# A change to a kernel

A Trainium2 kernel in raw Bass. Each change is traced through the code before it is run; then its result is given, and at the end why.

## The reference

~~~python
import numpy as np
import jax
import jax.numpy as jnp
def _softmax(x, axis=-1):
    return jax.nn.softmax(x, axis=axis)
def _gelu(x):
    return jax.nn.gelu(x, approximate=True)
def _silu(x):
    return jax.nn.silu(x)
def _sigmoid(x):
    return jax.nn.sigmoid(x)
def _layernorm(x, axis=-1, eps=1e-05):
    m = jnp.mean(x, axis=axis, keepdims=True)
    v = jnp.var(x, axis=axis, keepdims=True)
    return (x - m) / jnp.sqrt(v + eps)
def _scatter_add(tgt, idx, src, axis=0):
    return tgt.at[idx].add(src)
def _segment_sum(src, seg, n):
    return jax.ops.segment_sum(src, seg, n)
kernel_name = 'mk_adaln_d1_jaxref_r8_2eb056'
def setup_inputs(seed: int=0):
    np.random.seed(seed)
    _w = jnp.asarray
    def _L0_attn_setup():
        import math
        import jax, jax.numpy as jnp
        import numpy as np
        D_MODEL = 128
        N_HEADS = 16
        D_K = D_MODEL // N_HEADS
        D_C = 32
        B, S = (2, 256)
        key = jax.random.key(seed)
        ks = jax.random.split(key, 7)
        sd = lambda fan_in: 1.0 / math.sqrt(fan_in)
        return {'x': jax.random.normal(ks[0], (B, S, D_MODEL), dtype=jnp.float32), 'W_dq': jax.random.uniform(ks[1], (D_MODEL, D_C), minval=-sd(D_MODEL), maxval=sd(D_MODEL), dtype=jnp.float32), 'W_uq': jax.random.uniform(ks[2], (D_C, N_HEADS * D_K), minval=-sd(D_C), maxval=sd(D_C), dtype=jnp.float32), 'W_dkv': jax.random.uniform(ks[3], (D_MODEL, D_C), minval=-sd(D_MODEL), maxval=sd(D_MODEL), dtype=jnp.float32), 'W_uk': jax.random.uniform(ks[4], (D_C, N_HEADS * D_K), minval=-sd(D_C), maxval=sd(D_C), dtype=jnp.float32), 'W_uv': jax.random.uniform(ks[5], (D_C, N_HEADS * D_K), minval=-sd(D_C), maxval=sd(D_C), dtype=jnp.float32), 'W_o': jax.random.uniform(ks[6], (N_HEADS * D_K, D_MODEL), minval=-sd(N_HEADS * D_K), maxval=sd(N_HEADS * D_K), dtype=jnp.float32)}
    _L0_attn_in = _L0_attn_setup()
    def _L0_ffn_setup():
        import jax, jax.numpy as jnp
        import numpy as np
        B, T, C = (2, 64, 128)
        I = 512
        E = 8
        K = 2
        key = jax.random.key(seed)
        ks = jax.random.split(key, 8)
        s = 0.02
        return {'x': jax.random.normal(ks[0], (B, T, C), jnp.float32), 'Wr1': jax.random.normal(ks[1], (C, C // 4), jnp.float32) * s, 'br1': jnp.zeros((C // 4,), jnp.float32), 'Wr2': jax.random.normal(ks[2], (C // 4, E), jnp.float32) * s, 'br2': jnp.zeros((E,), jnp.float32), 'Ws1': jax.random.normal(ks[3], (C, I), jnp.float32) * s, 'bs1': jnp.zeros((I,), jnp.float32), 'Ws2': jax.random.normal(ks[4], (I, C), jnp.float32) * s, 'bs2': jnp.zeros((C,), jnp.float32), 'We1': jax.random.normal(ks[5], (E, C, I), jnp.float32) * s, 'be1': jnp.zeros((E, I), jnp.float32), 'We2': jax.random.normal(ks[6], (E, I, C), jnp.float32) * s, 'be2': jnp.zeros((E, C), jnp.float32)}
    _L0_ffn_in = _L0_ffn_setup()
    _L0_c = _w((lambda *s: np.random.randn(*s).astype(np.float32) * 0.05)(2, 128))
    _L0_wmod = _w((lambda *s: np.random.randn(*s).astype(np.float32) * 0.05)(128, 6 * 128) * 128 ** (-0.5))
    _d = {'L0_attn_x': _L0_attn_in['x'], 'L0_attn_W_dq': _L0_attn_in['W_dq'], 'L0_attn_W_uq': _L0_attn_in['W_uq'], 'L0_attn_W_dkv': _L0_attn_in['W_dkv'], 'L0_attn_W_uk': _L0_attn_in['W_uk'], 'L0_attn_W_uv': _L0_attn_in['W_uv'], 'L0_attn_W_o': _L0_attn_in['W_o'], 'L0_ffn_Wr1': _L0_ffn_in['Wr1'], 'L0_ffn_br1': _L0_ffn_in['br1'], 'L0_ffn_Wr2': _L0_ffn_in['Wr2'], 'L0_ffn_br2': _L0_ffn_in['br2'], 'L0_ffn_Ws1': _L0_ffn_in['Ws1'], 'L0_ffn_bs1': _L0_ffn_in['bs1'], 'L0_ffn_Ws2': _L0_ffn_in['Ws2'], 'L0_ffn_bs2': _L0_ffn_in['bs2'], 'L0_ffn_We1': _L0_ffn_in['We1'], 'L0_ffn_be1': _L0_ffn_in['be1'], 'L0_ffn_We2': _L0_ffn_in['We2'], 'L0_ffn_be2': _L0_ffn_in['be2'], 'L0_c': _L0_c, 'L0_wmod': _L0_wmod}
    _x0 = _d['L0_attn_x']
    _d['L0_attn_x'] = jax.random.normal(jax.random.fold_in(jax.random.key(seed), 1), (2, 1024, 128), dtype=_x0.dtype)
    del _x0
    return _d
def reference(L0_attn_x, L0_attn_W_dq, L0_attn_W_uq, L0_attn_W_dkv, L0_attn_W_uk, L0_attn_W_uv, L0_attn_W_o, L0_ffn_Wr1, L0_ffn_br1, L0_ffn_Wr2, L0_ffn_br2, L0_ffn_Ws1, L0_ffn_bs1, L0_ffn_Ws2, L0_ffn_bs2, L0_ffn_We1, L0_ffn_be1, L0_ffn_We2, L0_ffn_be2, L0_c, L0_wmod):
    def _L0_attn_ref(x, W_dq, W_uq, W_dkv, W_uk, W_uv, W_o):
        import math
        import jax, jax.numpy as jnp
        import numpy as np
        D_MODEL = 128
        N_HEADS = 16
        D_K = D_MODEL // N_HEADS
        D_C = 32
        B, S = (2, 256)
        Bx, Sx, _ = x.shape
        c_q = x @ W_dq
        Q = (c_q @ W_uq).reshape(Bx, Sx, N_HEADS, D_K)
        c_kv = x @ W_dkv
        K = (c_kv @ W_uk).reshape(Bx, Sx, N_HEADS, D_K)
        V = (c_kv @ W_uv).reshape(Bx, Sx, N_HEADS, D_K)
        scores = jnp.einsum('bqhd,bkhd->bhqk', Q, K) / math.sqrt(D_K)
        causal = jnp.tril(jnp.ones((Sx, Sx), dtype=bool))
        scores = jnp.where(causal, scores, -jnp.inf)
        attn = jax.nn.softmax(scores, axis=-1)
        out = jnp.einsum('bhqk,bkhd->bqhd', attn, V).reshape(Bx, Sx, N_HEADS * D_K)
        return out @ W_o
    def _L0_ffn_ref(x, Wr1, br1, Wr2, br2, Ws1, bs1, Ws2, bs2, We1, be1, We2, be2):
        import jax, jax.numpy as jnp
        import numpy as np
        B, T, C = (2, 64, 128)
        I = 512
        E = 8
        K = 2
        Bb, Tt, Cc = x.shape
        xf = x.reshape(-1, Cc)
        logits = jax.nn.relu(xf @ Wr1 + br1) @ Wr2 + br2
        gates = jax.nn.softmax(logits, axis=-1)
        tg, ti = jax.lax.top_k(gates, K)
        tg = jax.nn.softmax(tg / K, axis=-1)
        out = jax.nn.silu(xf @ Ws1 + bs1) @ Ws2 + bs2
        for e in range(E):
            h = jax.nn.silu(xf @ We1[e] + be1[e]) @ We2[e] + be2[e]
            w = jnp.sum(tg * (ti == e), axis=-1)
            out = out + w[:, None] * h
        return out.reshape(Bb, Tt, Cc)
    x = L0_attn_x
    mod = (_silu(L0_c) @ L0_wmod).reshape(L0_c.shape[0], 6, 1, -1)
    sa, ca, ga, sb, cb, gb = (mod[:, 0], mod[:, 1], mod[:, 2], mod[:, 3], mod[:, 4], mod[:, 5])
    ga = (2 * (ga >= 0) - 1) * jnp.maximum(jnp.abs(ga), 0.25)
    gb = (2 * (gb >= 0) - 1) * jnp.maximum(jnp.abs(gb), 0.25)
    h = _layernorm(x, axis=-1) * (1 + ca) + sa
    x = x + ga * _L0_attn_ref(h, L0_attn_W_dq, L0_attn_W_uq, L0_attn_W_dkv, L0_attn_W_uk, L0_attn_W_uv, L0_attn_W_o)
    h = _layernorm(x, axis=-1) * (1 + cb) + sb
    x = x + gb * _L0_ffn_ref(h, L0_ffn_Wr1, L0_ffn_br1, L0_ffn_Wr2, L0_ffn_br2, L0_ffn_Ws1, L0_ffn_bs1, L0_ffn_Ws2, L0_ffn_bs2, L0_ffn_We1, L0_ffn_be1, L0_ffn_We2, L0_ffn_be2)
    return x
_drawn_inputs = setup_inputs
def setup_inputs(seed=0):
    import zlib
    import numpy as np
    out = dict(_drawn_inputs(seed))
    spreads = {'L0_ffn_br1': (0.0, 2.0),
     'L0_ffn_br2': (0.0, 2.0),
     'L0_ffn_bs1': (0.0, 2.0),
     'L0_ffn_bs2': (0.0, 2.0),
     'L0_ffn_be1': (0.0, 2.0),
     'L0_ffn_be2': (0.0, 2.0)}
    factors = {'L0_attn_W_dq': 8.0,
     'L0_attn_W_uq': 8.0,
     'L0_attn_W_dkv': 8.0,
     'L0_attn_W_uk': 8.0,
     'L0_attn_W_uv': 8.0,
     'L0_attn_W_o': 8.0,
     'L0_ffn_Wr1': 31.125,
     'L0_ffn_Wr2': 15.67,
     'L0_ffn_Ws1': 26.184,
     'L0_ffn_Ws2': 17.798,
     'L0_ffn_We1': 25.163,
     'L0_ffn_We2': 18.665}
    for name, (base, spread) in spreads.items():
        noise = np.random.default_rng([zlib.crc32(name.encode()), seed]).standard_normal(out[name].shape)
        drawn = base * np.exp(spread * noise) if base else spread * noise
        out[name] = jnp.asarray(drawn.astype(out[name].dtype))
    for name, factor in factors.items():
        out[name] = (out[name] * factor).astype(out[name].dtype)
    return out
~~~

## The kernel

This version passes the check below. Parts that the changes do not touch are left out, as marked.

~~~python
from contextlib import ExitStack
import concourse.bass as bass
from concourse import mybir
ALU = mybir.AluOpType
ACT = mybir.ActivationFunctionType
AX_X = mybir.AxisListType.X
F32 = mybir.dt.float32
BF16 = mybir.dt.bfloat16
U32 = mybir.dt.uint32
I32 = mybir.dt.int32
P = 128
LOWEST = -3.0e38
ONES2 = 1.0019378662109375
EPS = 1e-5
HQ = 4
DK = 8
VW = 32
CROSS = 72
HALF = 512
# ... lines 20 to 40 left out
MAXU = max_units()
SCORE = score_units()
NM = len(MAXU)
NU = len(SCORE)
# ... lines 45 to 55 left out
OUT = 3
BETWEEN = {(0, 7): [("xturn", 2, 0)], (0, 10): [("xturn", 3, 0), ("proj", 4, 0), ("proj", 5, 0)],
           (0, 14): [("proj", 6, 0)], (0, 18): [("proj", 7, 0)], (0, 23): [("val", 2, 0)], (0, 28): [("val", 3, 0)],
           (2, 3): [("mod", 0, 0)], (2, 9): [("gates", 0, 0)]}
LATE = {(3, 10): ("rowmod", 0, 0),
# ... lines 61 to 67 stand in the diff
    order = []
    maxes = [(t, k) for t in range(tasks) for k in range(NM)]
    turns = []
    outs = []
    group = 0
    def turn_due():
        for x in turns:
            x[0] -= 1
        while turns and turns[0][0] <= 0:
            order.append(("turn", *turns.pop(0)[1]))
# ... lines 78 to 85 left out
    for _ in range(AHEAD):
        next_max()
    for g in range(tasks * NU):
# ... lines 89 to 91 left out
        for _ in range(3 if g < CATCH_UP else 1):
            next_max()
        while group < tasks * NG:
# ... lines 95 to 97 left out
            for k in range(group % NG, group % NG + pair):
                order.append(("weigh", group // NG, k))
                if k in LAST_GROUP:
                    outs.append((g + OUT, (group // NG, LAST_GROUP.index(k))))
            group += pair
        while outs and outs[0][0] <= g:
            order.append(("out", *outs.pop(0)[1]))
    while group < tasks * NG:
        order.append(("weigh", group // NG, group % NG))
# ... lines 107 to 115 stand in the diff
    assert (B, S, C) == (2, 1024, 128)
    NT = B * S // P
    NE = we1.shape[0]
    FF = ws1.shape[1]
    NF = FF // P
    NQ = 16 // HQ
    T = B * NQ
    ORDER = attention_order(T)
# ... lines 124 to 129 left out
    RING = 3
# ... lines 131 to 143 left out
    with ExitStack() as ctx:
        def sb(name, shape, dt):
            return ctx.enter_context(nc.sbuf_tensor(name, shape, dt))
        def sem(name):
            return ctx.enter_context(nc.semaphore(name))
        sc = ctx.enter_context(nc.psum_tensor("sc", [P, RING, 512], F32))
        mx = ctx.enter_context(nc.psum_tensor("mx", [P, RING, 512], F32))
        oacc = ctx.enter_context(nc.psum_tensor("oacc", [P, 2, 512], F32))
        aux = mx[:, 1:3, :]
        bank = [sc[:, 0, :], sc[:, 1, :], sc[:, 2, :], mx[:, 0, :]]
        x_sb = sb("x_sb", [P, NT, C], F32)
# ... lines 155 to 161 left out
        wr1_sb = sb("wr1_sb", [P, 32], F32)
        br1_sb = sb("br1_sb", [32, 1], F32)
# ... lines 164 to 166 left out
        ident = sb("ident", [P, P], F32)
        identb = sb("identb", [P, P], BF16)
        after = sb("after", [P, HQ, P], BF16)
# ... lines 170 to 176 left out
        wog = sb("wog", [P, B, C], F32)
# ... lines 178 to 187 left out
        parts = sb("parts", [P, 2, 3, NT * P], BF16)
# ... lines 189 to 197 left out
        osb = sb("osb", [P, 2, 512], F32)
        r1 = osb
        rden = sb("rden", [P, 2, 4, HQ], F32)
        attn = sb("attn", [P, NT, C], F32)
# ... lines 202 to 206 left out
        aT = [hT[:, 1024:1536], hT[:, 1536:2048], hT[:, 1536:2048], osb[:, 0, :]]
# ... lines 208 to 227 left out
        h2T = hT
        r1T = free[0:33, 8192:8192 + 2 * NT * P].bitcast(F32)
        rowm = free[:, 4096:4096 + 4 * B * C].bitcast(F32).rearrange("p (k b c) -> p k b c", k=2, b=B)
        lg = sb("lg", [P, NT, NE], F32)
# ... lines 232 to 255 left out
        before = spare[:, 0, 128:128 + NE * NE].rearrange("p (a e) -> p a e", e=NE)
# ... lines 257 to 277 left out
        kd = nc.dram_tensor("k_parts", [B, 3, DK, NH, S], BF16, kind="Internal").ap()
        qd = nc.dram_tensor("q_parts", [B, 2, 3, DK, NH, HALF], BF16, kind="Internal").ap()
# ... lines 280 to 302 left out
        QK = [(b, kq, half) for b in range(B) for half in range(2) for kq in range(2)]
# ... lines 304 to 308 left out
        def freed(x):
            return (s["act_free"] if x in ON_ACT else s["aux_free"], FREED[x])
# ... lines 311 to 313 left out
        def _(sp):
            xv = x.rearrange("b (n p) c -> p (b n) c", p=P)
            def load_x(g):
                sp.dma_start(x_sb[:, 4 * g:4 * g + 4, :], xv[:, 4 * g:4 * g + 4, :]).then_inc(x_in[g], 16)
            load_x(0)
            for dst, src in ((wd_sb[:, 0, :], wdqT), (wd_sb[:, 1, :], wdkvT), (wu_sb[:, 0, :], wuq),
                             (wu_sb[:, 1, :], wuk), (wu_sb[:, 2, :], wuv)):
                sp.dma_start(dst, src).then_inc(s["wq_in"], 16)
            for g in range(1, 4):
                load_x(g)
            sp.dma_start(wo_sb[:, :], wo).then_inc(s["wo_in"], 16)
            sp.wait_ge(s["ones_ready"], 1)
            for r3 in range(3):
                sp.dma_start(S3[CROSS:CROSS + 3, r3, 0, :].rearrange("r (m n) -> r m n", n=HALF),
                             ones3.unsqueeze(1).broadcast_to([3, HQ * S // HALF, HALF])).then_inc(s["ones_out"], 16)
            def store_first(half):
                cols = slice(HALF * half, HALF * half + HALF)
                for kq in range(2):
                    for part in range(3):
                        sp.wait_ge((s["hi_ready"], s["mid_ready"], s["lo_ready"])[part], done(0, kq, half))
                        dst = qd[0, half, part, :, 0:HQ, :] if kq else kd[0, part, :, 0:HQ, cols]
                        sp.dma_start(dst.rearrange("d h n -> h d n"),
                                     parts[0:HQ * DK, kq, part, cols]).then_inc(s[("k_out", "q_out")[kq]], 16)
            def store_parts(b):
                h0 = 0 if b else HQ
                for part in range(3):
                    sp.wait_ge((s["hi_ready"], s["mid_ready"], s["lo_ready"])[part], done(b, 0, 1))
                    sp.dma_start(kd[b, part, :, h0:NH, :].rearrange("d h n -> h d n"),
                                 parts[DK * h0:P, 0, part, b * S:(b + 1) * S]).then_inc(parts_out[b], 16)
                for part in range(3):
                    sp.wait_ge((s["hi_ready"], s["mid_ready"], s["lo_ready"])[part], done(b, 1, 1))
                    for c in range(2):
                        cols = slice(b * S + HALF * c, b * S + HALF * c + HALF)
                        sp.dma_start(qd[b, c, part, :, h0:NH, :].rearrange("d h n -> h d n"),
                                     parts[DK * h0:P, 1, part, cols]).then_inc(parts_out[b], 16)
            def load_k(t, cols, sem):
# ... lines 350 to 354 left out
            def load_q(t, c, sem):
                r3, b, u = place_of(t)
                for a in range(3):
                    src = qd[b, c, a, :, HQ * u:HQ * u + HQ, :].rearrange("d h n -> d (h n)")
                    sp.dma_start(S3[24 * a:24 * a + 24, r3, 1, QW * c:QW * c + QW],
                                 src.unsqueeze(0).broadcast_to([3, DK, QW])).then_inc(sem, 16)
            def load(t):
                r3, b, _ = place_of(t)
# ... lines 363 to 368 left out
            def neg_rows(t, c):
                r3, _, _ = place_of(t)
                sp.wait_ge(*freed(("turn", t, c)))
# ... lines 372 to 374 left out
            for dst, src in ((wr1_sb[:, :], wr1), (br1_sb[:, :], br1), (wr2_sb[0:32, :], wr2),
# ... lines 376 to 378 left out
                sp.dma_start(dst, src).then_inc(s["w2_in"], 16)
# ... lines 380 to 403 left out
            sp.wait_ge(s["score_ready"], NU * (T - 1))
# ... lines 405 to 422 left out
        def _(pool):
            link = [0]
            def chained(ins):
                link[0] += 1
                ins.then_inc(s["chain_p"], 1)
                pool.wait_ge(s["chain_p"], link[0])
# ... lines 429 to 431 left out
            pool.tensor_copy(identb[:, :], ident[:, :]).then_inc(s["const_ready"], 1)
            chained(pool.memset(after[:, :, :], 0.0))
            pool.affine_select(out=after[:, :, :], in_=after[:, :, :], compare_op=ALU.is_ge, fill=LOWEST,
                               base=0, pattern=[[0, HQ], [1, P]], channel_multiplier=-1).then_inc(s["const_ready"], 1)
            chained(pool.memset(later[:, :], 0.0))
            pool.affine_select(out=later[:, HALF - P:HALF], in_=later[:, HALF - P:HALF], compare_op=ALU.is_ge,
                               fill=LOWEST, base=0, pattern=[[-1, P]], channel_multiplier=1).then_inc(s["const_ready"], 1)
# ... lines 439 to 444 left out
            def low(n, r):
                b, kq, half = QK[n]
                cols = slice(b * S + 512 * half, b * S + 512 * half + 512)
# ... lines 448 to 451 left out
            def residue(n):
                b, kq, half = QK[n]
                cols = slice(b * S + 512 * half, b * S + 512 * half + 512)
                pool.wait_ge(*freed(("proj", n, 0)))
# ... lines 456 to 490 left out
            def values(t):
                _, b, u = place_of(t)
                if b == 0:
                    pool.wait_ge(s["v_done"], 2)
                else:
                    pool.wait_ge(*freed(("val", 3, 0)))
# ... lines 497 to 499 left out
                pool.tensor_copy(vb[:, t % 2, :, :, 0:DK],
                                 src.rearrange("p j (h d) -> p j h d", h=HQ)).then_inc(s["vb_ready"], 1)
            def second_rstd(g):
                ns = slice(4 * g, 4 * g + 4)
                pool.wait_ge(s["var2_ready"], g + 1)
                chained(pool.tensor_scalar(rst[:, ns].bitcast(I32), var[:, ns].bitcast(I32), -0.5, float(0x5F3759DF),
                                           ALU.mult, ALU.add))
                for _ in range(3):
                    chained(pool.tensor_tensor(nwt[:, ns], rst[:, ns], rst[:, ns], ALU.mult))
                    chained(pool.tensor_tensor(nwt[:, ns], nwt[:, ns], var[:, ns], ALU.mult))
                    chained(pool.tensor_scalar(nwt[:, ns], nwt[:, ns], -0.5, 1.5, ALU.mult, ALU.add))
                    chained(pool.tensor_tensor(rst[:, ns], rst[:, ns], nwt[:, ns], ALU.mult))
                for n in range(4 * g, 4 * g + 4):
                    pool.tensor_scalar(xn[:, n, :], x_sb[:, n, :], mv[:, n, 0:1], rst[:, n:n + 1], ALU.subtract,
                                       ALU.mult).then_inc(s["xn2_ready"], 1)
            def hidden_rows(g):
# ... lines 516 to 520 left out
                pool.tensor_tensor(rows[:, tiles, :], rows[:, tiles, :],
                                   rowm[:, 0, g // 2:g // 2 + 1, :].broadcast_to([P, 4, C]),
                                   ALU.add).then_inc(s["h2_ready"], 1)
# ... lines 524 to 526 left out
            for kind, t, k in ORDER:
# ... lines 528 to 532 left out
                elif kind == "proj":
                    split.append((t, 0))
                elif kind == "rowmod":
                    pool.wait_ge(parts_out[1], 16 * 9)
                    pool.wait_ge(s["neg3_ready"], turned_rows)
                    chained(pool.memset(r1T[32:33, :], 1.0))
# ... lines 539 to 545 stand in the diff
                        if step == NORM_AT:
                            second_rstd(g)
                            hidden_rows(g)
                    norms = [(g, step + 1) for g, step in norms if step < NORM_AT]
                    for n, step in split:
# ... lines 551 to 575 left out
        def _(act):
# ... lines 577 to 592 left out
            def hi(n):
                b, kq, half = QK[n]
                if n < 4:
                    act.wait_ge(s["qk_ready"], n + 1)
                else:
                    act.wait_ge(*freed(("proj", n, 0)))
                act.activation(parts[:, kq, 0, b * S + 512 * half:b * S + 512 * half + 512],
                               qk_bank[n % 3] if n < 4 else raw[n % 4], ACT.Copy).then_inc(s["hi_ready"], 1)
            def mid(n):
                b, kq, half = QK[n]
# ... lines 603 to 606 left out
                act.activation(parts[:, kq, 1, b * S + 512 * half:b * S + 512 * half + 512], r1[:, n % 2, :] if n < 4 else raw[n % 4],
                               ACT.Copy).then_inc(s["mid_ready"], 1)
            def v_out(g):
                act.wait_ge(s["v_ready"], g + 1)
                act.activation(
                    valt[:, 4 * g:4 * g + 4, :], bank[g].rearrange("p (n c) -> p n c", n=4),
                    ACT.Copy).then_inc(s["v_done"], 1)
# ... lines 614 to 636 left out
            def exps(t, k):
                c, j, h, n, q0, w, _ = SCORE[k]
# ... lines 639 to 643 left out
                src = sc[:, g % RING, 0:n * w].rearrange("p (h n) -> p h n", h=n)
                at = q0 - HALF * c
                act.activation(pr[:, group % NBUF, h:h + n, at:at + w], src, ACT.Exp,
                               scale=float(DK) ** -0.5).then_inc(s["exp_done"], 1)
            def o_out(t, c):
# ... lines 649 to 655 stand in the diff
            def value_out(g, a):
# ... lines 657 to 669 stand in the diff
                act.wait_ge(s["aux_ready"], a + 1)
                act.wait_ge(s["pad_ready"], 1)
                act.activation(r1T[0:32, 512 * g:512 * g + 512], mx[0:32, a % RING, :], ACT.Relu,
                               bias=br1_sb[:, 0:1]).then_inc(s["act_free"], 1)
            shared_bias = b1_sb[:, NF * NE:NF * NE + NF]
# ... lines 675 to 679 left out
            weighed = []
            split = []
            for kind, t, k in ORDER:
                if kind == "score":
# ... lines 684 to 690 left out
                    if weighed and weighed[0][0] <= NU * t + k:
                        o_out(*weighed.pop(0)[1])
                    at = NU * t + k
                elif kind == "proj":
                    raw_out(t, PLACE[kind, t, k])
                    split.append((t, 0))
                elif kind == "val":
                    value_out(t, PLACE[kind, t, k])
                elif kind == "weigh" and k in LAST_GROUP:
# ... lines 700 to 717 stand in the diff
            def wt_out(g):
                act.wait_ge(s["wt_ready"], g + 1)
                act.activation(wT[:, 512 * g:512 * g + 512], bank[3][0:NE + 1, :], ACT.Copy
                               ).then_inc(s["wT_ready"], 1)
# ... lines 722 to 724 left out
            act.activation(tiledp.rearrange("p k n a i -> p (k n a i)"), tiled.rearrange("p k n a i -> p (k n a i)"), ACT.Copy,
# ... lines 726 to 744 left out
            def y_copy(i):
# ... lines 746 to 748 left out
                act.activation(yst[:, i % ROWS, :], oacc[:, i % 2, 0:P], ACT.Copy).then_inc(s["y_done"], 1)
# ... lines 750 to 765 left out
        def _(dve):
            link = [0]
            def chained(ins):
                link[0] += 1
                ins.then_inc(s["chain_v"], 1)
                dve.wait_ge(s["chain_v"], link[0])
# ... lines 772 to 781 left out
            def aggregate(ns, done):
# ... lines 783 to 789 left out
                dve.tensor_tensor(var[:, ns[0]:ns[-1] + 1], mv[:, ns[0]:ns[-1] + 1, 1], eps[:, ns[0]:ns[-1] + 1],
                                  ALU.add).then_inc(done, 1)
# ... lines 792 to 794 left out
            def residue(n):
                b, kq, half = QK[n]
# ... lines 797 to 811 left out
            dve.tensor_scalar(scl[:, 0, :], modT[:, 1, :], 1.0, None, ALU.add).then_inc(s["mod_done"], 1)
# ... lines 813 to 829 left out
            def mod_out(a):
                dve.wait_ge(s["aux_ready"], a + 1)
                chained(dve.tensor_copy(modT[:, 2:6, :], mx[:, a % RING, 0:4 * B].rearrange("p (j b) -> p j b", b=B)))
                dve.tensor_scalar(scl[:, 1, :], modT[:, 4, :], 1.0, None, ALU.add).then_inc(s["aux_free"], 1)
# ... lines 834 to 836 left out
            def gates_out(a):
                dve.wait_ge(s["lo_ready"], 8)
                dve.wait_ge(s["aux_ready"], a + 1)
# ... lines 840 to 843 left out
                dve.scalar_tensor_tensor(out=gB[:, :, :, :], in0=gabs, scalar=0.25, in1=gsgn,
                                         op0=ALU.max, op1=ALU.mult).then_inc(s["aux_free"], 1)
                dve.wait_ge(*freed(("gates", 0, 0)))
# ... lines 847 to 850 left out
            def rowmod_out(a):
                dve.wait_ge(parts_out[1], 16 * 9)
                dve.wait_ge(s["aux_ready"], a + 1)
                mod = mx[:, a % RING, :].rearrange("p (k b c) -> p k b c", k=2, b=B)
                dve.tensor_copy(rowm[:, 0], mod[:, 0])
                dve.tensor_scalar(rowm[:, 1], mod[:, 1], 1.0, None, ALU.add).then_inc(s["aux_free"], 1)
                dve.wait_ge(*freed(("rowmod", 0, 0)))
                dve.sem_inc(s["rowm_ready"], 1)
# ... lines 859 to 871 stand in the diff
            def second_var(g):
                ns = slice(4 * g, 4 * g + 4)
                for n in range(4 * g, 4 * g + 4):
                    ins = dve.bn_aggr(mv[:, n, :], stats[:, n, :])
                chained(ins)
                dve.tensor_tensor(var[:, ns], mv[:, ns, 1], eps[:, ns], ALU.add).then_inc(s["var2_ready"], 1)
            def second_rstd(g):
                ns = slice(4 * g, 4 * g + 4)
                dve.wait_ge(s["var2_ready"], g + 1)
                chained(dve.tensor_scalar(rst[:, ns].bitcast(I32), var[:, ns].bitcast(I32), -0.5, float(0x5F3759DF),
                                          ALU.mult, ALU.add))
                for _ in range(3):
                    chained(dve.scalar_tensor_tensor(out=nwt[:, ns], in0=rst[:, ns], scalar=-0.5, in1=rst[:, ns],
                                                     op0=ALU.mult, op1=ALU.mult))
                    chained(dve.tensor_tensor(nwt[:, ns], nwt[:, ns], var[:, ns], ALU.mult))
                    chained(dve.scalar_tensor_tensor(out=rst[:, ns], in0=nwt[:, ns], scalar=1.5, in1=rst[:, ns],
                                                     op0=ALU.add, op1=ALU.mult))
                for n in range(4 * g, 4 * g + 4):
                    normalise(n, s["xn2_ready"])
            def hidden_turned(g, a):
# ... lines 892 to 909 stand in the diff
                for n in range(4 * g + 2 * part, 4 * g + 2 * part + 2):
                    ins = dve.max_index(topi[:, n, :], top[:, n, :], lg[:, n, :])
                chained(ins)
            def max_unit(t, k, a):
                c, i, h, n, _, w, diagonal, place = MAXU[k]
                dve.wait_ge(s["aux_ready"], a + 1)
                if diagonal:
                    d = DIAGONAL.index((t, k))
                    if d >= 2:
                        dve.wait_ge(*freed(("max", *DIAGONAL[d - 2])))
# ... lines 920 to 926 left out
                ins.then_inc(s["aux_free"], 1)
            def maxima(t, c):
                dve.wait_ge(*freed(("max", t, LAST_MAX[c])))
# ... lines 930 to 932 left out
                                  negate=True).then_inc(s["negm_ready"], 1)
            def neg_out(t, c, a):
                dve.wait_ge(s["aux_ready"], a + 1)
                if t >= 1:
# ... lines 937 to 949 stand in the diff
            bests = []
            for a, (kind, t, k) in enumerate(AUX):
                if (kind, t, k) in ON_ACT:
                    continue
# ... lines 954 to 973 left out
                elif kind == "gates":
                    gates_out(a)
                elif kind == "rowmod":
                    rowmod_out(a)
# ... lines 978 to 986 stand in the diff
                        second_var(t)
                        second_rstd(t)
# ... lines 989 to 1003 stand in the diff
            chained(dve.tensor_tensor(sel, iota8[:, :].unsqueeze(1).unsqueeze(1).broadcast_to([P, 2, NT, NE]),
                                      topf.rearrange("p n k -> p k n").unsqueeze(3).broadcast_to([P, 2, NT, NE]),
                                      ALU.is_equal))
            dve.tensor_tensor(chosen[:, NE:].rearrange("p (n e) -> p n e", e=NE), sel[:, 0], sel[:, 1],
                              ALU.add).then_inc(s["chosen_ready"], 1)
            chained(dve.tensor_tensor(gt[:, :, :], lg[:, :, :], top[:, :, 0:1].broadcast_to([P, NT, NE]), ALU.subtract))
# ... lines 1010 to 1064 left out
            def bias_out(c):
                tiles = slice(4 * c, 4 * c + 4)
                part = spare[:, c, :].rearrange("p (n c) -> p n c", n=4)
# ... lines 1068 to 1079 left out
            dve.scalar_tensor_tensor(out=goal[:, :], in0=slot[:, :], scalar=-1.0, in1=unused[:, :],
                                     op0=ALU.add, op1=ALU.add).then_inc(s["goal_ready"], 1)
# ... lines 1082 to 1084 left out
            dve.scalar_tensor_tensor(out=pg[:, :, 1], in0=tw[:, :, 1], scalar=-1.0, in1=gsm[:, :],
                                     op0=ALU.add, op1=ALU.mult).then_inc(s["gs_ready"], 1)
            tile_experts()
            def weigh_experts():
# ... lines 1089 to 1093 left out
                dve.tensor_tensor(wgt[:, :, 0:NE], wsel[:, 0], wsel[:, 1], ALU.add).then_inc(s["wgt_ready"], 1)
# ... lines 1095 to 1137 left out
            for g in range(4):
# ... lines 1139 to 1146 left out
                dve.tensor_tensor(yout[:, tiles, :], yk[:, tiles, 0, :], acc[:, tiles, :], ALU.add).then_inc(s["y_ready"], 1)
        @block.tensor
        def _(pe):
# ... lines 1150 to 1168 left out
            def project_to(dst, n):
                b, kq, half = QK[n]
# ... lines 1171 to 1192 left out
            def ring_free(a):
                pe.wait_ge(*freed(AUX[a - RING]))
            def project_late(n, a):
                pe.wait_ge(s["hT_ready"], QK[n][2] + 3)
                ring_free(a)
                project_to(mx[:, a % RING, :], n).then_inc(s["aux_ready"], 1)
            def values_late(g, a):
                pe.wait_ge(s["hT_ready"], g + 1)
                ring_free(a)
                values_to(mx[:, a % RING, :], g).then_inc(s["aux_ready"], 1)
            def mod_late(a):
# ... lines 1204 to 1208 left out
                ins.then_inc(s["aux_ready"], 1)
            def gates_late(a):
# ... lines 1211 to 1216 left out
                ins.then_inc(s["aux_ready"], 1)
            def max_scores(t, k, a):
                c, i, h0, n, k0, w, diagonal, _ = MAXU[k]
                r3, _, _ = place_of(t)
# ... lines 1221 to 1227 left out
                dst = mx[:, a % RING, :]
# ... lines 1229 to 1234 left out
                ins.then_inc(s["aux_ready"], 1)
            def turn_max(t, c, a):
                pe.wait_ge(s["neg3_ready"], 2 * t + c + 1)
                ring_free(a)
                pe.transpose(mx[0:3 * HQ * 4, a % RING, 0:64].bitcast(BF16),
                             neg3[:, c, :, :].rearrange("p a c -> p (a c)"), identb[:, :]).then_inc(s["aux_ready"], 1)
            def score_unit(t, k):
                c, j, h0, n, q0, w, diagonal = SCORE[k]
                r3, _, _ = place_of(t)
                g = NU * t + k
                if g >= RING:
                    pe.wait_ge(s["exp_done"], g - RING + 1)
# ... lines 1247 to 1252 left out
                dst = sc[:, g % RING, :]
# ... lines 1254 to 1263 left out
            def weigh(t, k):
                c, j = GROUPS[k]
                at = max(HALF * c, P * j) - HALF * c
# ... lines 1267 to 1270 left out
                if j == 0 and t >= 1:
                    pe.wait_ge(s["o_done"], 2 * t + c - 1)
                for h in range(HQ):
                    ins = pe.matmul(oacc[VW * h:VW * h + VW, c, at:HALF], vb[:, t % 2, j, h, :],
                                    pr[:, group % NBUF, h, at:HALF], start=(j == 0), stop=(j == 4 * c + 3))
                ins.then_inc(s["pv_done"], 1)
            def turn_out(t, c, a):
                pe.wait_ge(s["o_done"], 2 * t + c + 1)
                ring_free(a)
# ... lines 1280 to 1285 stand in the diff
                    for b in range(B):
# ... lines 1287 to 1325 stand in the diff
            def up_part(c, f, dst):
                return pe.matmul(dst, sh_up[:, P * f:P * f + P], h2T[:, 512 * c:512 * c + 512], start=True, stop=True)
            def up(c, fs):
                for f in fs:
# ... lines 1330 to 1332 left out
            def down_main(c, i, dst):
# ... lines 1334 to 1358 left out
                down_main(c, i, bank[3])
                ins = down_bias(c, i, bank[3], False)
                if i == 3:
                    ins.then_inc(s["shared_dn"], 1)
# ... lines 1363 to 1368 stand in the diff
                a = PLACE.get((kind, t, k))
                if kind == "max":
                    max_scores(t, k, a)
                    if t == 0 and k < AHEAD:
                        fill(sc[:, 2, :], 2)
# ... lines 1374 to 1385 left out
                elif kind == "score":
                    score_unit(t, k)
                    if t == 0 and k < CATCH_UP:
                        fill(oacc[:, 1, :], 1)
                elif kind == "weigh":
# ... lines 1391 to 1415 stand in the diff
            pe.wait_ge(s["chosen_ready"], 1)
            pe.wait_ge(s["act_free"], len(BY_ACT))
            pe.wait_ge(s["aux_free"], len(BY_DVE))
            pfx = aux[:, 1, 0:(NT + 1) * NE]
# ... lines 1420 to 1463 left out
            def turn_rows(i):
# ... lines 1465 to 1467 left out
                pe.transpose(aux[:, i % 2, 0:P], xrow[:, i % FREE, :], ident[:, :]).then_inc(s["xt_ready"], 1)
# ... lines 1469 to 1506 left out
def kernel(**inputs):
# ... lines 1508 to 1513 left out
    NE, F = a["ffn_be1"].shape
# ... lines 1515 to 1532 left out
~~~

## The check

Each version is built for the chip and then run in the instruction-level simulator with its race detector on. The run must end, and the outputs must be finite and agree with the reference within bounds. A version can fail by a data race, a semaphore race, a deadlock, NaN or inf, wrong values, a read of memory that it has not written, or a refusal by the build. The simulator fills memory that was never written with NaN and refuses most reads of bytes that still belong to an earlier tile.

## Change 1, to the kernel above

~~~diff
--- before.py
+++ after.py
@@ -61,7 +61,7 @@
         (4, 3): ("at", 0, 0), (4, 7): ("wo", 0, 0), (4, 23): ("x2t", 0, 0), (4, 27): ("rt", 0, 0), (4, 31): ("lg", 0, 0),
         (5, 3): ("at", 1, 0), (5, 7): ("wo", 1, 0), (5, 23): ("x2t", 1, 0), (5, 27): ("rt", 1, 0), (5, 31): ("lg", 1, 0),
         (7, 18): ("at", 2, 0), (7, 21): ("wo", 2, 0), (7, 30): ("x2t", 2, 0), (7, 33): ("rt", 2, 0), (7, 36): ("lg", 2, 0)}
-ON_ACT = {("proj", 4, 0), ("proj", 5, 0), ("proj", 6, 0), ("proj", 7, 0), ("val", 2, 0), ("val", 3, 0), ("at", 0, 0), ("at", 1, 0), ("at", 3, 0), ("x2t", 0, 0), ("x2t", 1, 0), ("x2t", 3, 0), ("rt", 0, 0), ("rt", 1, 0)}
+ON_ACT = {("proj", 4, 0), ("proj", 5, 0), ("proj", 6, 0), ("proj", 7, 0), ("val", 2, 0), ("val", 3, 0), ("at", 0, 0), ("at", 1, 0), ("at", 3, 0), ("at", 3, 1), ("x2t", 0, 0), ("x2t", 1, 0), ("x2t", 3, 0), ("x2t", 3, 1), ("rt", 0, 0), ("rt", 1, 0)}
 NORM_AT = 6
 HI_AT, RES_AT, MID_AT, LOW_AT = 2, 3, 6, 7
 def attention_order(tasks):
@@ -107,9 +107,11 @@
         if group % NG in LAST_GROUP:
             outs.append((0, (group // NG, LAST_GROUP.index(group % NG))))
         group += 1
-    order += [("out", *x) for _, x in outs]
-    order += [(kind, 3, 0) for kind in ("at", "wo", "x2t", "rt", "lg")]
+    order += [("out", *x) for _, x in outs[:-1]]
+    order += [(kind, 3, h) for kind in ("half", "at", "wo", "x2t", "rt", "lg") for h in range(2)]
     return order
+def span(g, h):
+    return (4 * g + 2 * h, 2) if g == 3 else (4 * g, 4)
 def adaln_layer(nc, x, cT, wmod, wdqT, wdkvT, wuq, wuk, wuv, wo, wr1, br1, wr2, br2,
                 ws1, ws2, bs2, we1, we2, be2, b1T, out):
     B, S, C = x.shape
@@ -539,7 +541,7 @@
                     pool.sem_inc(s["pad_ready"], 1)
                 elif kind == "wo" and t < 2:
                     norms.append((t, 0))
-                elif kind == "x2t" and t >= 2:
+                elif kind == "x2t" and t >= 2 and k == t - 2:
                     hidden_rows(t)
                 elif kind == "score":
                     for g, step in norms:
@@ -649,7 +651,8 @@
                 act.wait_ge(s["pv_done"], NG * t + LAST_GROUP[c] + 1)
                 if t >= 1:
                     act.wait_ge(s["aux_ready"], PLACE["out", t - 1, c] + 1)
-                act.activation(osb[:, c, :], oacc[:, c, :], ACT.Copy).then_inc(s["o_done"], 1)
+                for cols in ([slice(0, 256), slice(256, 512)] if (t, c) == (T - 1, 1) else [slice(0, 512)]):
+                    act.activation(osb[:, c, cols], oacc[:, c, cols], ACT.Copy).then_inc(s["o_done"], 1)
             def raw_out(n, a):
                 act.wait_ge(s["aux_ready"], a + 1)
                 act.activation(raw[n % 4], mx[:, a % RING, :], ACT.Copy).then_inc(s["act_free"], 1)
@@ -657,13 +660,16 @@
                 act.wait_ge(s["aux_ready"], a + 1)
                 act.activation(valt[:, 4 * g:4 * g + 4, :], mx[:, a % RING, :].rearrange("p (n c) -> p n c", n=4),
                                ACT.Copy).then_inc(s["act_free"], 1)
-            def attn_turned(g, a):
+            def attn_turned(g, h, a):
+                n, w = span(g, h)
                 act.wait_ge(s["aux_ready"], a + 1)
-                act.activation(aT[g], mx[:, a % RING, :], ACT.Copy).then_inc(s["act_free"], 1)
-            def hidden_turned(g, a):
+                act.activation(aT[g][:, P * n - 512 * g:P * (n + w) - 512 * g], mx[:, a % RING, 0:P * w],
+                               ACT.Copy).then_inc(s["act_free"], 1)
+            def hidden_turned(g, h, a):
+                n, w = span(g, h)
                 act.wait_ge(s["aux_ready"], a + 1)
                 act.wait_ge(s["lo_ready"], 8)
-                act.activation(h2T[:, 512 * g:512 * g + 512], mx[:, a % RING, :], ACT.Identity,
+                act.activation(h2T[:, P * n:P * (n + w)], mx[:, a % RING, 0:P * w], ACT.Identity,
                                bias=modT[:, 3, g // 2:g // 2 + 1],
                                scale=scl[:, 1, g // 2:g // 2 + 1]).then_inc(s["act_free"], 1)
             def router_relu(g, a):
@@ -700,18 +706,20 @@
                     weighed.append((at + 1, (t, LAST_GROUP.index(k))))
                 elif kind == "out" and weighed and weighed[0][1] == (t, k):
                     o_out(*weighed.pop(0)[1])
+                elif kind == "half" and k == 0:
+                    o_out(*weighed.pop(0)[1])
                 elif (kind, t, k) in ON_ACT:
                     a = PLACE[kind, t, k]
                     if kind == "at":
-                        attn_turned(t, a)
-                        if t == 3:
+                        attn_turned(t, k, a)
+                        if t == 3 and k == 1:
                             act.wait_ge(s["w2_in"], 16 * 9)
                             act.activation(turned[:, 0:1], ident[:, 0:1], ACT.Silu)
                             silu(0, range(NF))
                             silu(1, (0, 1))
                     elif kind == "x2t":
-                        hidden_turned(t, a)
-                        if t == 3:
+                        hidden_turned(t, k, a)
+                        if t == 3 and k == 1:
                             silu(1, (2,))
                     else:
                         router_relu(t, a)
@@ -859,13 +867,14 @@
             def attn_turned(g, a):
                 dve.wait_ge(s["aux_ready"], a + 1)
                 dve.tensor_copy(aT[g], mx[:, a % RING, :]).then_inc(s["aux_free"], 1)
-            def second_x(g, a):
+            def second_x(g, h, a):
+                n, w = span(g, h)
                 dve.wait_ge(s["aux_ready"], a + 1)
-                dve.tensor_tensor(x_sb[:, 4 * g:4 * g + 4, :], mx[:, a % RING, :].rearrange("p (n c) -> p n c", n=4),
-                                  x_sb[:, 4 * g:4 * g + 4, :], ALU.add).then_inc(s["aux_free"], 1)
+                dve.tensor_tensor(x_sb[:, n:n + w, :], mx[:, a % RING, 0:P * w].rearrange("p (n c) -> p n c", n=w),
+                                  x_sb[:, n:n + w, :], ALU.add).then_inc(s["aux_free"], 1)
             def second_stats(g, part):
-                if part == 0:
-                    dve.wait_ge(*freed(("wo", g, 0)))
+                if part == 0 or g == 3:
+                    dve.wait_ge(*freed(("wo", g, part if g == 3 else 0)))
                 for n in range(4 * g + 2 * part, 4 * g + 2 * part + 2):
                     ins = dve.bn_stats(stats[:, n, :], x_sb[:, n, :])
                 chained(ins)
@@ -892,18 +901,21 @@
                 dve.wait_ge(s["aux_ready"], a + 1)
                 dve.tensor_scalar(h2T[:, 512 * g:512 * g + 512], mx[:, a % RING, :], scl[:, 1, g // 2:g // 2 + 1],
                                   modT[:, 3, g // 2:g // 2 + 1], ALU.mult, ALU.add).then_inc(s["aux_free"], 1)
-            def router_relu(g, a):
+            def router_relu(g, h, a):
+                n, w = span(g, h)
                 dve.wait_ge(s["aux_ready"], a + 1)
                 dve.wait_ge(s["pad_ready"], 1)
-                dve.tensor_scalar(r1T[0:32, 512 * g:512 * g + 512], mx[0:32, a % RING, :], br1_sb[:, 0:1], 0.0,
+                dve.tensor_scalar(r1T[0:32, P * n:P * (n + w)], mx[0:32, a % RING, 0:P * w], br1_sb[:, 0:1], 0.0,
                                   ALU.add, ALU.max).then_inc(s["aux_free"], 1)
-            def logits_out(g, a):
+            def logits_out(g, h, a):
+                n, w = span(g, h)
                 dve.wait_ge(s["aux_ready"], a + 1)
-                dve.tensor_copy(lg[:, 4 * g:4 * g + 4, :], mx[:, a % RING, 0:4 * NE].rearrange("p (n e) -> p n e", e=NE)
+                dve.tensor_copy(lg[:, n:n + w, :], mx[:, a % RING, 0:w * NE].rearrange("p (n e) -> p n e", e=NE)
                                 ).then_inc(s["aux_free"], 1)
-            def best_two(g):
-                dve.wait_ge(*freed(("lg", g, 0)))
-                for n in range(4 * g, 4 * g + 4):
+            def best_two(g, h=0):
+                dve.wait_ge(*freed(("lg", g, h)))
+                n0, w = span(g, h)
+                for n in range(n0, n0 + w):
                     ins = dve.max(top[:, n, :], lg[:, n, :])
                 chained(ins)
             def best_index(g, part):
@@ -937,13 +949,17 @@
                     dve.wait_ge(s["negrow"], 16 * (2 * t + c - 1))
                 dve.tensor_copy(negT[:, c, :], mx[0:3 * HQ * 4, a % RING, 0:64].bitcast(BF16)).then_inc(s["aux_free"], 1)
             def attn_out(t, c, a):
+                part_out(t, c, 0, 4, a)
+            def half_out(h, a):
+                part_out(T - 1, 1, 2 * h, 2, a)
+            def part_out(t, c, i, w, a):
                 _, b, u = place_of(t)
                 dve.wait_ge(s["aux_ready"], a + 1)
-                ps = mx[:, a % RING, :].rearrange("p (i h c) -> p i h c", i=4, h=HQ)
-                chained(dve.reciprocal(rden[:, c, :, :], ps[:, :, :, DK]))
-                dst = attn[:, 8 * b + 4 * c:8 * b + 4 * c + 4, HQ * DK * u:HQ * DK * u + HQ * DK]
+                ps = mx[:, a % RING, 0:P * w].rearrange("p (i h c) -> p i h c", i=w, h=HQ)
+                chained(dve.reciprocal(rden[:, c, i:i + w, :], ps[:, :, :, DK]))
+                dst = attn[:, 8 * b + 4 * c + i:8 * b + 4 * c + i + w, HQ * DK * u:HQ * DK * u + HQ * DK]
                 dve.tensor_tensor(dst.rearrange("p i (h c) -> p i h c", h=HQ), ps[:, :, :, 0:DK],
-                                  rden[:, c, :, :].unsqueeze(3).broadcast_to([P, 4, HQ, DK]),
+                                  rden[:, c, i:i + w, :].unsqueeze(3).broadcast_to([P, w, HQ, DK]),
                                   ALU.mult).then_inc(s["aux_free"], 1)
             dve.wait_ge(s["const_ready"], 5)
             norms = []
@@ -978,9 +994,15 @@
                 elif kind == "at":
                     attn_turned(t, a)
                 elif kind == "wo":
-                    second_x(t, a)
+                    second_x(t, k, a)
                     if t < 2:
                         norms.append((t, 0))
+                    elif t == 3 and k == 0:
+                        second_stats(t, 0)
+                    elif t == 3:
+                        second_stats(t, 1)
+                        second_var(t)
+                        second_rstd(t)
                     else:
                         second_stats(t, 0)
                         second_stats(t, 1)
@@ -989,15 +1011,20 @@
                 elif kind == "x2t":
                     hidden_turned(t, a)
                 elif kind == "rt":
-                    router_relu(t, a)
+                    router_relu(t, k, a)
                 elif kind == "lg":
-                    logits_out(t, a)
+                    logits_out(t, k, a)
                     if t < 2:
                         bests.append((t, 0))
+                    elif t == 3:
+                        best_two(t, k)
+                        best_index(t, k)
                     else:
                         best_two(t)
                         best_index(t, 0)
                         best_index(t, 1)
+                elif kind == "half":
+                    half_out(k, a)
                 else:
                     attn_out(t, k, a)
             chained(dve.tensor_copy(topf[:, :, :], topi[:, :, 0:2]))
@@ -1280,6 +1307,13 @@
                 for i in range(4):
                     ins = pe.transpose(mx[:, a % RING, P * i:P * i + P], osb[:, c, P * i:P * i + P], ident[:, :])
                 ins.then_inc(s["aux_ready"], 1)
+            def turn_half(h, a):
+                pe.wait_ge(s["o_done"], 2 * T + h)
+                ring_free(a)
+                for i in range(2):
+                    at = P * (2 * h + i)
+                    ins = pe.transpose(mx[:, a % RING, P * i:P * i + P], osb[:, 1, at:at + P], ident[:, :])
+                ins.then_inc(s["aux_ready"], 1)
             def rowmod(a):
                 ring_free(a)
                 for k in range(2):
@@ -1287,39 +1321,45 @@
                         ins = pe.matmul(mx[:, a % RING, P * (2 * k + b):P * (2 * k + b) + P], csB[:, b, :],
                                         wmod_sb[:, C * (3 + k):C * (4 + k)], start=True, stop=True)
                 ins.then_inc(s["aux_ready"], 1)
-            def attn_turn(g, a):
-                pe.wait_ge(*freed(("out", NQ * (g // 2) + NQ - 1, g % 2)))
+            def attn_turn(g, h, a):
+                n, w = span(g, h)
+                pe.wait_ge(*freed(("half", 3, h) if g == 3 else ("out", NQ * (g // 2) + NQ - 1, g % 2)))
                 ring_free(a)
-                for i in range(4):
-                    ins = pe.transpose(mx[:, a % RING, P * i:P * i + P], attn[:, 4 * g + i, :], ident[:, :])
+                for i in range(w):
+                    ins = pe.transpose(mx[:, a % RING, P * i:P * i + P], attn[:, n + i, :], ident[:, :])
                 ins.then_inc(s["aux_ready"], 1)
-            def output_project(g, a):
+            def output_project(g, h, a):
+                n, w = span(g, h)
                 pe.wait_ge(s["wog_ready"], 1)
-                pe.wait_ge(*freed(("at", g, 0)))
+                pe.wait_ge(*freed(("at", g, h)))
                 ring_free(a)
-                for i in range(4):
-                    ins = pe.matmul(mx[:, a % RING, P * i:P * i + P], aT[g][:, P * i:P * i + P], wog[:, g // 2, :],
+                for i in range(w):
+                    at = P * (n + i) - 512 * g
+                    ins = pe.matmul(mx[:, a % RING, P * i:P * i + P], aT[g][:, at:at + P], wog[:, g // 2, :],
                                     start=True, stop=True)
                 ins.then_inc(s["aux_ready"], 1)
-            def x2_turn(g, a):
+            def x2_turn(g, h, a):
+                n0, w = span(g, h)
                 ring_free(a)
-                for i in range(4):
-                    n = 4 * g + i
+                for i in range(w):
+                    n = n0 + i
                     pe.wait_ge(s["xn2_ready"], n + 1)
                     ins = pe.transpose(mx[:, a % RING, P * i:P * i + P], xn[:, n, :], ident[:, :])
                 ins.then_inc(s["aux_ready"], 1)
-            def route(g, a):
+            def route(g, h, a):
+                n, w = span(g, h)
                 pe.wait_ge(s["w2_in"], 16 * 9)
-                pe.wait_ge(*freed(("x2t", g, 0)))
+                pe.wait_ge(*freed(("x2t", g, h)))
                 ring_free(a)
-                pe.matmul(mx[0:32, a % RING, :], wr1_sb[:, :], h2T[:, 512 * g:512 * g + 512],
+                pe.matmul(mx[0:32, a % RING, 0:P * w], wr1_sb[:, :], h2T[:, P * n:P * (n + w)],
                           start=True, stop=True).then_inc(s["aux_ready"], 1)
-            def logits(g, a):
+            def logits(g, h, a):
+                n0, w = span(g, h)
                 pe.wait_ge(s["pad_ready"], 1)
-                pe.wait_ge(*freed(("rt", g, 0)))
+                pe.wait_ge(*freed(("rt", g, h)))
                 ring_free(a)
-                for i in range(4):
-                    n = 4 * g + i
+                for i in range(w):
+                    n = n0 + i
                     ins = pe.matmul(mx[:, a % RING, NE * i:NE * i + NE], r1T[:, P * n:P * n + P], wr2_sb[:, :],
                                     start=True, stop=True)
                 ins.then_inc(s["aux_ready"], 1)
@@ -1363,6 +1403,9 @@
             def fill(dst, n):
                 for _ in range(n):
                     pe.matmul(dst, identb[:, :], parts[:, 0, 0, 0:HALF], start=True, stop=True)
+            def fill_late(n):
+                for _ in range(n):
+                    pe.matmul(sc[:, 2, 0:P], identb[:, :], identb[:, :], start=True, stop=True)
             pe.wait_ge(s["mod_done"], 1)
             pe.wait_ge(s["r1_ready"], 4)
             for kind, t, k in ORDER:
@@ -1391,25 +1434,31 @@
                     weigh(t, k)
                 elif kind == "rowmod":
                     rowmod(a)
+                elif kind == "half":
+                    turn_half(k, a)
+                    if k == 1:
+                        fill_late(4)
                 elif kind == "at":
-                    attn_turn(t, a)
+                    attn_turn(t, k, a)
+                    if t == 3 and k == 1:
+                        fill_late(4)
                 elif kind == "wo":
-                    output_project(t, a)
-                    if t == 3:
+                    output_project(t, k, a)
+                    if t == 3 and k == 1:
                         pe.wait_ge(s["exp_done"], NU * T)
-                        pe.wait_ge(s["o_done"], 2 * T)
+                        pe.wait_ge(s["o_done"], 2 * T + 1)
                         up(0, range(NF))
                         up(1, (0, 1))
                 elif kind == "x2t":
-                    x2_turn(t, a)
-                    if t == 3:
+                    x2_turn(t, k, a)
+                    if t == 3 and k == 1:
                         up(1, (2,))
                 elif kind == "rt":
-                    route(t, a)
-                    if t == 3:
+                    route(t, k, a)
+                    if t == 3 and k == 1:
                         up(1, (3,))
                 elif kind == "lg":
-                    logits(t, a)
+                    logits(t, k, a)
                 else:
                     turn_out(t, k, a)
             up(2, (0, 1))
~~~

### Trace

1. Inventory of the hunks.
 - `ON_ACT` gains `("at",3,1)` and `("x2t",3,1)`.
 - `attention_order` drops the last `out` and appends `half, at, wo, x2t, rt, lg`, each for `(3,0)` and `(3,1)`. `span` is new.
 - Pool: `hidden_rows(t)` now fires when `k == t - 2`.
 - ACT: the last `o_out` is split in two, giving two `o_done` increments. `attn_turned` and `hidden_turned` take spans. `half` triggers `o_out`, and the silus move to `k == 1`.
 - DVE: `second_x`, `second_stats`, `router_relu`, `logits_out`, `best_two`, `part_out` and `half_out` touch x_sb, stats, r1T, lg, top, rden and attn.
 - PE: `turn_half`, spans in five functions, `fill_late` on `sc[:,2,0:128]`, and the `o_done` wait raised to 2T+1.

2. Which entry does `outs[:-1]` remove? T = 2·4 = 8. Entries are appended in weigh order, so the last one pushed is (7,1). Its weigh needs the last scores, and its due time is at least g+3 or comes in the tail loop, so it is still queued. The tail reads out(7,0) if still pending, then half(3,0), half(3,1), at0, at1, wo0, wo1, x2t0, x2t1, rt0, rt1, lg0, lg1. The key "out",7,1 disappears. Printed readers are `PLACE["out", t - 1, c]`, reaching t-1 = 6, and `attn_turn`, which picks `("half", 3, h)` for g=3 and ("out",7,0) for g=2. The definitions of AUX, PLACE and FREED are left out. The consumers' final `else` branches treat every kind beyond the named ones as an aux item, and nothing printed excludes `half`.

3. Can ACT pop the wrong task at `half`? (7,0) is popped by a later score or by `kind == "out"` with a matching head. (7,1) is appended after the last score, with due at+1, so no score takes it. half k=0 pops (7,1), and `(t, c) == (T - 1, 1)` selects the two slices. half k=1 is not in `ON_ACT` and issues nothing on ACT.

4. `o_done` values. Tasks 0 to 6 give 14 and (7,0) gives 15. The first slice gives 16 and the second 17. `turn_half` waits 2T+h: 16 for h=0, which reads osb columns 0..255, and 17 for h=1, columns 256..511. Each matches the slice written. The earlier `weigh` wait at t=7, c=1 is 14, before the extra increment. The wait before `up` is 17, so both reads of oacc bank 1 are complete. Any `o_done` wait in omitted lines cannot be judged; PE code after `up` is covered by the 17.

5. Does the early transpose collide with ACT's second slice? ACT reads oacc bank 1 and writes osb columns 256..511. PE writes an mx bank and reads osb columns 0..255. Banks and bytes are both different. Overwriting osb[:,1] is preceded by the wait on `PLACE["out", 6, 1]+1`, so the previous transposes have finished.

6. DVE half. ps is 256 columns, i=2, h=4, so c=32=VW, and DK=8 picks the denominator as before. rden is `[:,1,2h:2h+2,:]`. The attn tile start is 8·1+4·1+2h = 12 or 14, equal to `span(3,h)`. The reciprocal is chained before it is used, and the one PSUM tensor input plus SBUF rden is legal. PE `attn_turn` waits `freed(("half", 3, h))`, so its two tiles are written.

7. `fill_late(4)` writes `sc[:,2,0:128]`. Could ACT still be reading that bank for an exp? The first call follows `turn_half(1)`, which waited for `o_done` 17. ACT is strict FIFO per the Trainium skill's TensorE page, and that increment belongs to a copy issued after all exps. The second call is later still. The silus that read sc banks await `up`, issued at wo1 after both fills. identb is [128,128] bf16 in both operands, written long before, N=128. The PE-to-PE overwrites of `sc[:, 2]` here, all with operands that start at partition 0, stay in order, and `start=True` leaves no stale sum for `up`, which starts fresh as well.

8. aT[3] = osb[:,0,:]. For h=0 the slice is 1536-1536=0 to 256; for h=1, 256 to 512. The write waits for its own `aux_ready`, which PE reaches only after out(7,0) finished reading osb[:,0]. `output_project` uses at = 128(n+i)-1536, that is 0, 128, then 256, 384, after `freed(("at", g, h))`. For g<3, span gives (4g,4) and the original ranges return.

9. Ring and deadlock. at0 waits for half0, or its ring predecessor out(7,0). wo0's ring predecessor is half1 (DVE); wo1's is at0 (ACT). ACT then sits in silu(0) after at1, awaiting `up`. PE reaches `up` after wo1, whose only ACT needs are at0 and at1, both issued before the silus. x2t0 awaits xn2_ready 13 and 14, from `second_rstd(3)` after wo1 on DVE; PE issues wo1 first. ACT order at x2t0, x2t1, silu(1,(2,)) meets PE x2t0, x2t1, up(1,(2,)). rt0 needs x2t0 and wo1, rt1 needs x2t1 and x2t0, lg0 needs rt0, and lg1 needs rt1. Every ring wait points backwards, and the silus' wait for `up` closes no cycle. Lines inside `up` are left out, but the counts of `up` and silu units are unchanged.

10. DVE statistics. After wo0, `second_stats(3,0)` waits freed(("wo",3,0)) and reads tiles 12, 13. After wo1, part 1 waits freed(("wo",3,1)) and reads 14, 15. `second_var` then aggregates four tiles whose bn_stats were chained. The counter increments stay in AUX order on both engines.

11. Router. h2T columns are 1536+256h; the PE route output is [32,256]; r1T columns match. Logits occupy 16 columns, and `lg[:, n:n+2]` follows. `best_two(3,k)` chains tiles 12+2k and 13+2k, and `best_index(3,k)` reads the same tiles. ACT `router_relu(g, a)` keeps its old signature and its calls, for t of 0 and 1, keep two arguments.

12. Pool `hidden_rows(3)`. For t=2 the condition is k=0, and for t=3 it is k=1: once each, so h2_ready is unchanged. Its opening lines are left out. If they named freed(("x2t",3,0)) to guard an in-place overwrite of xn, only half would be protected. For g<2, though, it is called right after `second_rstd(g)` at step 6, well before x2t at step 23, which suggests it depends on xn2_ready instead. This stays a residual risk.

13. After the loop, `aux_free` and `act_free` wait for the full BY_DVE and BY_ACT lengths. The wait for `pfx` therefore includes the split items, whichever mx slot they landed in.

14. Weighing: no fault appears in the printed lines. The riskiest new access is the pair of transposes from the freshly written half of osb, closed by `pe.wait_ge(s["o_done"], 2 * T + h)`; next is `fill_late` on sc bank 2, closed by the same wait at 17. What remains is omitted waits that name `("x2t",3,0)` or `o_done` 2T. The forecast is a pass.

Verdict before the run: it passes the check (chance of passing: 85 in 100).

### Result

The version passed the check. It also gave the right result on a Trainium2 chip.

## Why change 1 passed

A near version produced NaN or inf:

~~~text
NonfiniteError: parts has 118 nan elements, 0.1800537109375%
~~~

From that version to this one:

~~~diff
--- before.py
+++ after.py
@@ -1404,4 +1404,7 @@
                 for _ in range(n):
                     pe.matmul(dst, identb[:, :], parts[:, 0, 0, 0:HALF], start=True, stop=True)
+            def fill_late(n):
+                for _ in range(n):
+                    pe.matmul(sc[:, 2, 0:P], identb[:, :], identb[:, :], start=True, stop=True)
             pe.wait_ge(s["mod_done"], 1)
             pe.wait_ge(s["r1_ready"], 4)
@@ -1435,9 +1438,9 @@
                     turn_half(k, a)
                     if k == 1:
-                        fill(sc[:, 2, :], 1)
+                        fill_late(4)
                 elif kind == "at":
                     attn_turn(t, k, a)
                     if t == 3 and k == 1:
-                        fill(sc[:, 2, :], 1)
+                        fill_late(4)
                 elif kind == "wo":
                     output_project(t, k, a)
~~~

The easiest break is the operand of the late filler matmuls. `fill_late` reads only `identb[:, :]`. Pool writes that with `pool.tensor_copy(identb[:, :], ident[:, :])`, and the `turn_max` transposes already use it. Its destination `sc[:, 2, 0:P]` is idle: `turn_half(1)` first passes `pe.wait_ge(s["o_done"], 2 * T + h)` at 17. ACT raises that count with a copy issued after every exp.

The near version called `fill(sc[:, 2, :], 1)` in those two places. That helper's moving operand is `parts[:, 0, 0, 0:HALF]`, which is 128 × 512 = 65536 elements, and 118 / 65536 = 0.18005%, the message's figure. So the message points to this read. The early fills read the same slice at t == 0 and pass. Likely the bytes of `parts` hold other data by the tail, for example fp32 or other words that read as NaN in bf16, but the reusing lines are left out.

The deciding rule is inferred from the message and the diff together: the message names only `parts`, and the diff removes only the two late matmuls that read it, so the simulator refuses a non-finite matmul operand even where the product is unused. Whether the near version would harm a chip was not run.

The split itself holds because the first ACT slice raises `o_done` to 16 and the second to 17, matching the two waits.

The trace in hindsight. One detail of step 9 is false: `out(7,0)` is not the ring predecessor of at0. `attn_turn` for g=2 waits for `out(7,0)`, so that entry stands before `("at", 2, 0)` at (7, 18), and with `RING = 3` the entry three places before at0 is `("lg", 2, 0)`. That entry also lies earlier in the order, so the conclusion of step 9 stands. The deciding step is 7: it gives `identb` as both operands of `fill_late`, and 17 as the count that frees bank 2. It treats the filler as a bank and ordering question, and does not ask what a late read of `parts` would have met, which is the near version's fault.

The other counts of steps 4, 8 and 9 recount correctly: `o_done` 14, 15, 16, 17; aT[3] offsets 0, 128, 256, 384; ring predecessors half1 for wo0 and at0 for wo1.

Steps 2, 7, 9 and 12 rest partly on left-out lines: the AUX and FREED tables, the banks that the silus read, the body of `up`, and the opening of `hidden_rows`. The pass and the chip run settle the doubts about omitted waits naming `("x2t",3,0)` or `o_done` 2T for this version.

To carry over. When a dummy matmul is added late to keep TensorE busy, check that its source bytes still hold finite data of that dtype at that time, since the simulator reports NaN in an operand even if the result is thrown away. Check also that its PSUM bank has no pending reader.
